# A change to a kernel

A Trainium2 kernel in Tile. Each change is traced through the code before it is run; then its result is given, and at the end why.

## The inputs

From the reference program:

~~~python
kernel_name = 'mk_adj_preln_d2_adj_128_7406d0'
~~~

The reference program's inputs, by name, type and shape:

~~~text
x: float32 [16, 1024, 128]
adj: float32 [16, 1024, 1024]
nodemask: int32 [16, 1024]
L0_gnn_Wq: float32 [128, 128]
L0_gnn_bq: float32 [128]
L0_gnn_Wk: float32 [128, 128]
L0_gnn_bk: float32 [128]
L0_gnn_Wv: float32 [128, 128]
L0_gnn_bv: float32 [128]
L0_gnn_Wo: float32 [128, 128]
L0_gnn_bo: float32 [128]
L1_gnn_Wr1: float32 [128, 128]
L1_gnn_Wx1: float32 [128, 128]
L1_gnn_b1: float32 [128]
L1_gnn_g1: float32 [128]
L1_gnn_be1: float32 [128]
L1_gnn_Wr2: float32 [128, 128]
L1_gnn_Wx2: float32 [128, 128]
L1_gnn_b2: float32 [128]
L1_gnn_g2: float32 [128]
L1_gnn_be2: float32 [128]
L1_gnn_Wr3: float32 [128, 128]
L1_gnn_Wx3: float32 [128, 128]
L1_gnn_b3: float32 [128]
L1_gnn_g3: float32 [128]
L1_gnn_be3: float32 [128]
L1_gnn_Wl: float32 [384, 128]
L1_gnn_bl: float32 [128]
~~~

## The kernel

This version passes the check below. Parts that the changes do not touch are left out, as marked.

~~~python
import math
from contextlib import ExitStack
from functools import partial
import concourse.bass as bass
import concourse.tile as tile
from concourse import mybir
from concourse.masks import make_identity, make_upper_triangular
from concourse._compat import with_exitstack
F32 = mybir.dt.float32
BF = mybir.dt.bfloat16
F16 = mybir.dt.float16
U8 = mybir.dt.uint8
I32 = mybir.dt.int32
AF = mybir.ActivationFunctionType
ALU = mybir.AluOpType
AX = mybir.AxisListType
PSUM = bass.MemoryType.PSUM
DRAM = bass.MemoryType.DRAM
P = 128
LN_EPS = 1e-5
BN_EPS = 1e-5
NORM_EPS = 1e-12
BIG = 1e30
ROUNDS = 7
def tri(k):
    return k * (k + 1) // 2
@with_exitstack
def swept(ctx: ExitStack, tc: tile.TileContext, t: dict, out: bass.AP, flag: bass.AP):
    nc = tc.nc
    x, adj, nodemask = t["x"], t["adj"], t["nodemask"]
    B, N, D = x.shape
    H = 8
    HD = D // H
    NB = N // P
    HB = NB // 2
    HN = N // 2
    const = ctx.enter_context(tc.tile_pool(name="const", bufs=1))
    dram = ctx.enter_context(tc.tile_pool(name="dram", bufs=1, space=DRAM))
    x1_d = [dram.tile([P, NB, D], F32, name=f"x1_d{b}") for b in range(B)]
    h0_d = [dram.tile([P, NB, D], F32, name=f"h0_d{b}") for b in range(B)]
    acc_d = [[dram.tile([P, NB, D], F32, name=f"acc_d{i}_{b}") for b in range(B)] for i in range(2)]
    aT_d = [[dram.tile([P, NB, HN], F32, name=f"aT_d{b}_{c}") for c in range(2)] for b in range(B)]
    ident = const.tile([P, P], F32, name="ident")
    make_identity(nc, ident)
    ident_bf = const.tile([P, P], BF, name="ident_bf")
    nc.vector.tensor_copy(ident_bf, ident)
    ones = const.tile([P, P], F32, name="ones")
    nc.vector.memset(ones, 1.0)
    ln_eps = const.tile([P, 1], F32, name="ln_eps")
    nc.vector.memset(ln_eps, LN_EPS)
    def bcast_vec(where, name):
        v = where.tile([P, D], F32, name=f"bc_{name}")
        nc.sync.dma_start(v, t[name].partition_broadcast(P))
        return v
    def mid(ap, n):
        return ap.unsqueeze(1).to_broadcast([P, n, ap.shape[-1]])
    def last(ap, d):
        return ap.unsqueeze(2).to_broadcast([P, ap.shape[-1], d])
    ones_bf = const.tile([P, P], BF, name="ones_bf")
    nc.vector.memset(ones_bf, 1.0)
    names = ["L0_gnn_bv", "L0_gnn_bo"] + [f"L1_gnn_b{i + 1}" for i in range(3)]
    bias3 = const.tile([P, len(names), D], BF, name="bias3")
    nc.vector.memset(bias3, 0.0)
    def biases():
        n = len(names)
        vecs = [shared.tile([1, n, D], F32, name=f"vecs{i}", tag="mr", bufs=4) for i in range(2)]
        for i, name in enumerate(names):
            nc.gpsimd.dma_start(vecs[0][:, i, :], t[name].rearrange("(o d) -> o d", o=1))
        pieces = [
            shared.tile([1, n, D], BF, name=f"pieces{i}", tag="xin" if i else "mr", bufs=3 if i else 4)
# ... lines 71 to 78 left out
        yield
    def start_with(ps_tile, i, rows=3):
        n = ps_tile.shape[1]
        nc.tensor.matmul(
            ps_tile.rearrange("p k d -> p (k d)"), ones_bf[:rows], bias3[:rows, i, :].unsqueeze(1).to_broadcast([rows, n, D]),
            start=True, stop=False,
        )
    mr_d = [dram.tile([P, NB, N], BF, name=f"mr_d{b}") for b in range(B)]
    kill = const.tile([P, B, NB], F32, name="kill")
    mf = const.tile([P, B * NB], F32, name="mf")
    shared = ctx.enter_context(tc.tile_pool(name="shared", bufs=1))
    def edges(L, b, c, queue, where):
        turn = ((L * B + b) * 2 + c) % 4
        aT = where.tile([P, NB, HN], F32, name=f"aT_{L}_{b}_{c}", tag=f"aT{turn}", bufs=1)
        queue.dma_start(aT, aT_d[b][c])
        mrs = []
        for h in range(2):
            mr = shared.tile([P, HB, HN], BF, name=f"mr_{L}_{b}_{c}_{h}", tag="mr", bufs=4)
            queue.dma_start(mr, mr_d[b][:, h * HB : (h + 1) * HB, c * HN : (c + 1) * HN])
            mrs.append(mr)
        return aT, mrs
    def masks(aT, mrs):
        def piece(h, j):
            part = aT[:, h * HB + j : h * HB + j + 2, :].rearrange("p j n -> p (j n)")
            nc.vector.scalar_tensor_tensor(
                part, mrs[h][:, j : j + 2, :].rearrange("p j n -> p (j n)"), 0.0, part, ALU.is_equal, ALU.mult
            )
        return [partial(piece, h, j) for h in range(2) for j in range(0, HB, 2)]
    mf2 = const.tile([P, B * NB], F32, name="mf2")
    bn_eps = const.tile([P, 1], F32, name="bn_eps")
    nc.vector.memset(bn_eps, BN_EPS)
    minus_half = const.tile([P, NB], F32, name="minus_half")
    nc.vector.memset(minus_half, -0.5)
    ps_s = ctx.enter_context(tc.tile_pool(name="ps_s", bufs=2, space=PSUM))
    ps_o = ctx.enter_context(tc.tile_pool(name="ps_o", bufs=1, space=PSUM))
    ps_m = ctx.enter_context(tc.tile_pool(name="ps_m", bufs=1, space=PSUM))
    ps_d = ctx.enter_context(tc.tile_pool(name="ps_d", bufs=1, space=PSUM))
    ahead = {}
    def first_part(p1):
        pool = p1.enter_context(tc.tile_pool(name="p1", bufs=2))
        one = p1.enter_context(tc.tile_pool(name="p1one", bufs=1))
        small = p1.enter_context(tc.tile_pool(name="p1small", bufs=4))
        xts = {}
        def load_x(b):
            if b < B and b not in xts:
                xts[b] = shared.tile([P, NB, D], F32, name=f"xt_{b}", tag="xin", bufs=3)
                nc.sync.dma_start(xts[b], x[b].rearrange("(k p) d -> p k d", p=P))
        turns = [(b, c, m) for b in range(B) for c in range(2) for m in range(NB)]
        tiles = {}
        def load(i, queue=nc.sync):
            if i >= len(turns):
                return
            b, c, m = turns[i]
            a = pool.tile([P, HB, P], F32, name=f"a_{b}_{c}_{m}", tag="a", bufs=3)
            queue.dma_start(
                a, adj[b, c * HN : (c + 1) * HN, m * P : (m + 1) * P].rearrange("(k p) m -> p k m", p=P)
            )
            tiles[i] = a
# ... lines 137 to 142 left out
        raw = pool.tile([P, 4, D], F32, name="raw", tag="kT")
        for i, name in enumerate(names):
            nc.sync.dma_start(raw[:, i, :], t[f"L0_gnn_{name}"])
        attn_w = one.tile([P, 4, D], F32, name="attn_w")
        wts = {name: attn_w[:, i, :] for i, name in enumerate(names)}
        bk = one.tile([P, 1], F32, name="bk")
        nc.sync.dma_start(bk, t["L0_gnn_bk"].rearrange("(d o) -> d o", o=1))
        own = one.tile([P, 2], F32, name="own")
# ... lines 151 to 156 left out
        bq = one.tile([P, 3], F32, name="bq")
        nc.sync.dma_start(bq[:, 2:3], t["L0_gnn_bq"].rearrange("(d o) -> d o", o=1))
        nr_i = shared.tile([B * NB, P], I32, name="nr_i", tag="ad", bufs=2)
        nc.sync.dma_start(nr_i, nodemask.rearrange("b (k p) -> (b k) p", p=P))
        def turn_weights():
            wps = ps_d.tile([P, 4, D], F32, name="wps", tag="d")
            for i in range(4):
                nc.tensor.transpose(wps[:, i, :], raw[:, i, :], ident)
            yield
            nc.vector.tensor_copy(attn_w, wps)
            nc.vector.tensor_tensor(bq[:, 0:2], own, bq[:, 2:3].to_broadcast([P, 2]), ALU.mult)
            yield
        def node_masks():
            nr_f = shared.tile([B * NB, P], F32, name="nr_f", tag="ad", bufs=2)
            nc.vector.tensor_copy(nr_f, nr_i)
            mps = ps_d.tile([P, 512], F32, name="mps", tag="d")
            nc.tensor.transpose(mps[:, : B * NB], nr_f, ident[: B * NB, : B * NB])
            nc.vector.tensor_copy(mf, mps[:, : B * NB])
            nc.vector.tensor_tensor(mf2, mf, mf, ALU.mult)
            nc.vector.tensor_scalar(
                kill.rearrange("p b k -> p (b k)"), mf, 0.0, -1e5, ALU.is_equal, ALU.mult
            )
        v1_both = shared.tile([P, 2, NB, H, 32], F32, name="v1_both", tag="aT2")
# ... lines 180 to 183 left out
        never = one.tile([P, P], BF, name="never")
        nc.vector.tensor_scalar(never, ident, -BIG, None, ALU.mult)
        signs = one.tile([P, NB, 2, B], F32, name="signs")
        zeros = one.tile([P, B * 2 * NB], F32, name="zeros")
        nothing = one.tile([P, 1], F32, name="nothing")
        nc.vector.memset(nothing, 0.0)
        eps8 = one.tile([P, 32], F32, name="eps8")
        nc.vector.memset(eps8, 0.0)
        nc.vector.memset(eps8[:, HD : HD + 1], 1e-8)
        rden = one.tile([P, B * 2, HB, H], BF, name="rden")
        def layer_norm_relu(dst, src, name, lo=0, hi=NB):
            st = shared.tile([P, NB, 6], F32, name=f"st_{name}_{lo}", tag="lnst", bufs=2)
            mv = shared.tile([P, NB, 2], F32, name=f"mv_{name}_{lo}", tag="lnmv", bufs=2)
# ... lines 197 to 203 left out
            rs = shared.tile([P, 2, NB], F32, name=f"rs_{name}_{lo}", tag="lnrs", bufs=2)
# ... lines 205 to 215 left out
        def prepare(b):
            yield False
            xt = xts.pop(b)
            h = shared.tile([P, NB, D], F32, name=f"h_{b}", tag="s", bufs=2)
            hT = shared.tile([P, N], F32, name=f"hT_{b}", tag="s", bufs=2)
            def turned(c, bank=(ps_m, "m")):
                pt = bank[0].tile([P, 512], F32, name=f"pt_{b}_{c}", tag=bank[1])
                for i in range(HB):
                    nc.tensor.transpose(pt[:, i * P : (i + 1) * P], h[:, c * HB + i, :], ident)
                yield "evict"
                nc.scalar.copy(hT[:, c * HN : (c + 1) * HN], pt[:, :HN])
            kT = pool.tile([P, N], F32, name=f"kT_{b}", tag="kT")
            def query(c, bank=(ps_m, "m")):
                pq = bank[0].tile([P, 512], F32, name=f"pq_{b}_{c}", tag=bank[1])
                nc.tensor.matmul(pq, wts["Wq"], hT[:, c * HN : (c + 1) * HN], start=True, stop=True)
                yield "evict"
                for g in range(2):
                    nc.scalar.activation(
                        qTs[c][:, g, :], pq, AF.Identity, bias=bq[:, g : g + 1], scale=own[:, g : g + 1]
                    )
            def key(c, bank=(ps_m, "m")):
                cc = slice(c * HN, (c + 1) * HN)
                pk = bank[0].tile([P, 512], F32, name=f"pk_{b}_{c}", tag=bank[1])
                nc.tensor.matmul(pk, wts["Wk"], hT[:, cc], start=True, stop=True)
                yield "evict"
                nc.scalar.activation(kT[:, cc], pk, AF.Identity, bias=bk)
            v1 = v1s[b % 2]
            def value(c, bank=(ps_m, "m")):
                pv = bank[0].tile([P, HB, D], F32, name=f"pv_{b}_{c}", tag=bank[1])
                start_with(pv, 0)
                for i in range(HB):
                    n = (c * HB + i) * P
                    nc.tensor.matmul(
                        pv[:, i, :], hT[:, n : n + P], wts["Wv"], start=False, stop=(i == HB - 1)
                    )
                yield "evict"
                nc.scalar.copy(
                    v1[:, c * HB : (c + 1) * HB, :, :HD], pv.rearrange("p k (h d) -> p k h d", d=HD)
                )
            if b == 0:
# ... lines 256 to 268 left out
                qTs = [pool.tile([P, 2, HN], F32, name=f"qT_{b}_0", tag="qT")]
# ... lines 270 to 276 left out
            else:
# ... lines 278 to 285 left out
                qTs = [pool.tile([P, 2, HN], F32, name=f"qT_{b}_0", tag="qT")]
# ... lines 287 to 293 left out
            qTs.append(pool.tile([P, 2, HN], F32, name=f"qT_{b}_1", tag="qT"))
            yield True
            yield from query(1)
        def conclude(b, c, acc, xt):
            yield False
            cx = small.tile([P, HB, H, HD], F32, name=f"cx_{b}_{c}", tag="cx", bufs=1)
            oTs = []
            for g in range(2):
                oT = small.tile([P, HN], F32, name=f"oT_{b}_{c}_{g}", tag="oT", bufs=2)
                nc.scalar.copy(oT, acc[g])
                oTs.append(oT)
            for g in range(2):
                yield True
                on = ps_m.tile([P, HB, 4, 32], F32, name=f"on_{b}_{c}_{g}", tag="m")
# ... lines 308 to 312 left out
                rd = small.tile([P, HB, 4], F32, name=f"rd_{b}_{c}_{g}", tag="rd", bufs=2)
# ... lines 314 to 319 left out
            pc = ps_m.tile([P, 512], F32, name=f"pc_{b}_{c}", tag="m")
# ... lines 321 to 325 left out
            cxT = small.tile([P, HN], F32, name=f"cxT_{b}_{c}", tag="oT", bufs=2)
            nc.scalar.copy(cxT, pc)
            yield True
            pr = ps_m.tile([P, HB, D], F32, name=f"pr_{b}_{c}", tag="m")
# ... lines 330 to 337 left out
            if c == 1:
                yield False
                nc.sync.dma_start(x1_d[b], xt)
                yield from layer_norm_relu(xt, xt, f"b{b}")
                nc.sync.dma_start(h0_d[b], xt)
        def begin_sage():
            yield False
            load_weights(0)
            load_weights(1)
            yield False
            fetch_h0(0)
            fetch_h0(1)
            for i in range(2):
                ys.append(shared.tile([P, NB, D + 1], F32, name=f"y_{i}", tag="xin", bufs=3))
                nc.gpsimd.memset(ys[i][:, :, D:], 1.0)
            hT = shared.tile([P, N], F32, name="h_0_0", tag="ad", bufs=2)
# ... lines 354 to 361 left out
        def fetch_first(b, queue):
            first_rows[b] = shared.tile([P, N], F32, name=f"ad_0_{b}", tag="mr", bufs=4)
            queue.dma_start(first_rows[b], adj[b, :P, :])
        beside = []
        def take_on(steps, at):
            beside.insert(at, [steps, next(steps)])
        def go_on_with(*kinds):
            for steps in beside[::-1] if kinds == ("first",) else beside:
                if steps[1] in kinds:
                    steps[1] = next(steps[0], None)
                    if steps[1] is None:
                        beside.remove(steps)
                    return
        def attention():
            late = None
            def values(acc, v1, m, g, es, ws):
                for j in range(4):
                    nc.tensor.matmul(
                        acc[g][32 * j : 32 * j + 32, :], v1[:, m, 2 * j + g, :],
                        ws[j // 2][:, j % 2, :], start=(m == 0), stop=False,
                    )
                for j in range(4):
                    nc.tensor.matmul(
                        acc[g][32 * j : 32 * j + 32, :], eps8,
                        es[j // 2][:, j % 2, :], start=False, stop=(m == NB - 1),
                    )
            def turn_over(i):
# ... lines 389 to 392 left out
                pa = ps_m.tile([P, 512], F32, name=f"pa_{b}_{c}_{m}", tag="m")
# ... lines 394 to 396 left out
                aT = pool.tile([P, 1, HN], F32, name=f"aT_{b}_{c}_{m}", tag="aT", bufs=3)
                nc.scalar.copy(aT[:, 0, :], pa)
                nc.sync.dma_start(aT_d[b][c][:, m, :], aT[:, 0, :])
                nomask = pool.tile([P, 4, HN], BF, name=f"nomask_{b}_{c}_{m}", tag="nomask", bufs=3)
                nc.scalar.activation(
                    nomask[:, 0, :], aT[:, 0, :], AF.Relu, bias=1.0, scale=-1e38, accum_out=zeros[:, i : i + 1]
                )
                for r in range(1, 4):
                    nc.sync.dma_start(nomask[: P - 32 * r, r, :], nomask[32 * r :, 0, :])
                    nc.sync.dma_start(nomask[P - 32 * r :, r, :], nomask[: 32 * r, 0, :])
                tiles[i] = (aT, nomask)
            first_turns = [turn_over(i) for i in range(2)]
            weights = turn_weights()
# ... lines 410 to 425 left out
            def scores(i, g):
                if made.get("of") == (i, g):
                    return made["scores"]
                b, c, m = turns[i]
                _, qTs, kT, _ = ready[b]
                nomask = tiles[i][1]
                mm = slice(m * P, (m + 1) * P)
                scs = [
                    ps_s.tile([P, 2, HN], F32, name=f"sc_{b}_{c}_{m}_{g}_{q}", tag="sc")
                    for q in range(2)
                ]
                for j in range(4):
                    for r in range(4):
                        rows, to = slice(32 * r, 32 * r + 32), 32 * ((r + j) % 4)
                        nc.tensor.matmul(
                            scs[j // 2][to : to + 32, j % 2, :], never[rows, rows], nomask[rows, j, :],
                            start=True, stop=False, tile_position=(32 * r, to),
                        )
                for j in range(4):
                    rows = slice(32 * j, 32 * j + 32)
                    nc.tensor.matmul(
                        scs[j // 2][:, j % 2, :], kT[rows, mm], qTs[c][rows, g, :],
                        start=False, stop=True, tile_position=(32 * j, 0),
                    )
                made["of"], made["scores"] = (i, g), scs
                return scs
            for i, (b, c, m) in enumerate(turns):
                if m == 0:
                    if c == 0:
                        xt, _, _, v1 = ready[b]
                    acc = [ps_o.tile([P, HN], F32, name=f"acc_{b}_{c}_{g}", tag=f"acc{g}") for g in range(2)]
# ... lines 457 to 464 left out
                for g in range(2):
                    scs = scores(i, g)
                    go_on_with(f"half {c}")
                    if g == 0:
# ... lines 469 to 480 left out
                    for q in range(2):
                        e = pool.tile([P, 2, HN], F32, name=f"e_{b}_{c}_{m}_{g}_{q}", tag="e", bufs=4)
                        nc.scalar.activation(e, scs[q], AF.Exp, scale=1.0 / math.sqrt(HD))
                        es.append(e)
                    go_on_with("evict by VectorE")
                    for q in range(2):
                        w = pool.tile([P, 2, HN], F32, name=f"w_{b}_{c}_{m}_{g}_{q}", tag="w", bufs=4)
# ... lines 488 to 490 left out
                    if m == 0 and g == 0 and i > 0:
                        take_on(conclude(*done), 1 if c == 0 else 0)
                        go_on_with(False)
                    go_on_with("evict")
                    if g == 0:
                        next(turning, None)
                    go_on_with(False)
                    if i + g + 1 < len(turns):
                        made["next"] = partial(scores, i + g, 1 - g)
# ... lines 500 to 505 left out
        upto = one.tile([P, P], BF, name="upto")
        make_upper_triangular(nc, upto, 1.0, diag=True)
        beyond = one.tile([P, P], BF, name="beyond")
        make_upper_triangular(nc, beyond, 1.0, diag=False)
        one_bf = one.tile([P, 1], BF, name="one_bf")
        nc.vector.memset(one_bf, 1.0)
        changed = one.tile([P, NB * B], F32, name="changed")
        MAGIC = 1.5 * 2.0**23
        def each(ap):
            return ap.unsqueeze(1).to_broadcast([P, B, P])
        def each_half(ap):
            return ap.unsqueeze(1).to_broadcast([P, B // 2, P])
        def twice(ap):
            return ap.unsqueeze(2).to_broadcast([P, B, 2])
        def over_rows(pairs):
            return pairs.unsqueeze(2).to_broadcast([P, B, P // 2, 2])
        def in_pairs(tile_):
            return tile_.rearrange("p b (i t) -> p b i t", t=2)
        def dilation():
            rks = [shared.tile([P, B // 2, N + 2], BF, name=f"rk{i}", tag=f"aT{i}") for i in range(2)]
            for rk in rks:
                nc.gpsimd.memset(rk[:, :, 0:2], 0)
            def rk(b, lo, hi):
                return rks[b // (B // 2)][:, b % (B // 2), lo:hi]
            blocks = {}
            def open_block(k):
                left = small.tile([P, B], F32, name=f"left_{k}", tag="left", bufs=2)
                right = signs[:, k, 1, :]
                if k == 0:
                    nc.vector.memset(left, 0.0)
                if k == NB - 1:
                    nc.vector.memset(right, 0.0)
                blocks[k] = (left, right, {}, {})
            def fetch(k, b):
                if k == 0:
                    if b not in first_rows:
                        fetch_first(b, nc.gpsimd)
                    blocks[0][2][b] = first_rows.pop(b)
                    return
                ad = shared.tile([P, N], F32, name=f"ad_{k}_{b}", tag="ad", bufs=2)
                nc.sync.dma_start(ad, adj[b, k * P : (k + 1) * P, :])
                blocks[k][2][b] = ad
# ... lines 548 to 567 left out
            def fetch_removed(k, b):
                if k > 0:
                    gl = shared.tile([P, N], BF, name=f"gl_{k}_{b}", tag="gl", bufs=2)
                    nc.sync.dma_start(gl[:, : k * P], mr_d[b][:, k, : k * P])
                    blocks[k][3][b] = gl
            def survive(k, b):
                if k > 0:
                    part = rk(b, 2, 2 + k * P)
                    nc.vector.scalar_tensor_tensor(
                        part, part, 0.0, blocks[k][3].pop(b)[:, : k * P], ALU.add, ALU.is_gt,
                        accum_out=blocks[k][0][:, b : b + 1],
                    )
            def last_two(k):
                for b in (B - 2, B - 1):
                    survive(k, b)
                    yield
# ... lines 584 to 592 left out
            for k in range(NB):
# ... lines 594 to 598 left out
                up = shared.tile([P, B, P], BF, name=f"up_{k}", tag="mr", bufs=4)
                go_on = shared.tile([P, B, P], BF, name=f"go_on_{k}", tag="mr", bufs=4)
# ... lines 601 to 606 left out
                w = shared.tile([P, B, P], F16, name=f"w_{k}", tag="mr", bufs=4)
# ... lines 608 to 619 left out
                valid = shared.tile([P, B, P], BF, name=f"valid_{k}", tag="mr", bufs=4)
                cs = small.tile([P, 6, B], F32, name=f"cs_{k}", tag="cs", bufs=2)
                total, most, half, onw, last1, prev = (cs[:, i, :] for i in range(6))
                for c, hb in enumerate(halves):
                    pd = ps_d.tile([P, B // 2, P], BF, name=f"pd_{k}_{c}", tag="d")
# ... lines 625 to 630 left out
                    else:
# ... lines 632 to 637 left out
                        end16 = small.tile([P, B, 2], F16, name=f"end16_{k}", tag="at16", bufs=2)
# ... lines 639 to 649 left out
                final = shared.tile([P, B, P], BF, name=f"final_{k}", tag="mr", bufs=4)
                nc.vector.tensor_tensor(in_pairs(final), in_pairs(w), over_rows(end16), ALU.is_equal)
                yield 1.3, 1
                hit = shared.tile([P, B, P], BF, name=f"hit_{k}", tag="mr", bufs=4)
                gone = vb = None
                parts = small.tile([P, 2, B], F32, name=f"parts_{k}", tag="parts", bufs=2)
# ... lines 656 to 659 left out
                for r in range(ROUNDS):
                    v = small.tile([P, 5, B], F32, name=f"v_{k}_{r}", tag="v", bufs=2)
# ... lines 662 to 676 left out
                    at16 = small.tile([P, B, 2], F16, name=f"at16_{k}_{r}", tag="at16", bufs=2)
                    nc.vector.scalar_tensor_tensor(at16, twice(high), -4096.0, twice(c), ALU.mult, ALU.add)
                    if r in full:
                        vb = small.tile([P, 2, B, 2], BF, name=f"vb_{k}_{r}", tag="vb", bufs=2)
# ... lines 681 to 688 left out
                    gone = ps_d.tile([P, 512], F32, name=f"gone_{k}_{r}", tag="d")
# ... lines 690 to 696 left out
                th = small.tile([P, 4, B], F32, name=f"th_{k}", tag="th", bufs=2)
# ... lines 698 to 717 left out
                for c, hb in enumerate(halves):
                    pd = ps_d.tile([P, B // 2, P], BF, name=f"pr_{k}_{c}", tag="d")
# ... lines 720 to 728 left out
                def known(b):
                    if k > 0 and b < B:
                        gms[b] = shared.tile([P, N], BF, name=f"gm_{k}_{b}", tag="gm", bufs=2)
                        nc.sync.dma_start(gms[b][:, :n0], mr_d[b][:, k, :n0])
                known(0)
                for i in range(B + 2):
                    b = i
                    if b < B:
                        wrs[b] = pool.tile([P, N], F16, name=f"wr_{k}_{b}", tag="wr", bufs=2)
# ... lines 738 to 741 left out
                    if 0 <= b:
                        pe = ps_d.tile([P, NB, P], BF, name=f"pe_{k}_{b}", tag="d")
                        for j in range(NB):
                            nc.tensor.transpose(pe[:, j, :], ers[b][:, j * P : (j + 1) * P], ident_bf)
                        ets[b] = pool.tile([P, NB, P], BF, name=f"et_{k}_{b}", tag="et", bufs=2)
# ... lines 747 to 752 left out
                    if 0 <= b < B:
                        er = ers[b] = pool.tile([P, N], BF, name=f"er_{k}_{b}", tag="er", bufs=3)
# ... lines 755 to 805 left out
        def judge():
            still = small.tile([P, 3], F32, name="still", bufs=1)
            nc.vector.tensor_reduce(still[:, 0:1], changed, AX.X, ALU.add)
            rd = rden.rearrange("p a i h -> p (a i h)")
            fits = pool.tile([P, B * NB * H], F32, name="fits", tag="kT")
# ... lines 811 to 820 left out
            pf = ps_m.tile([P, 512], F32, name="pf", tag="m")
            nc.tensor.matmul(pf[:, :2], ones, still[:, 0:2], start=True, stop=True)
            bad = small.tile([1, 2], F32, name="bad", bufs=1)
# ... lines 824 to 827 left out
    def bank(name, tag):
        if tag == "g":
            return ps_s.tile([P, 2, 512], F32, name=name, tag="sc")[:, 0, :]
        where, tag = banks[tag]
        return where.tile([P, 512], F32, name=name, tag=tag)
    places = [("Wr1", "Wx1", "Wr2", "Wx2"), ("Wr3", "Wx3", "Wl0", "Wl1"), ("Wl2", "bl")]
    wts = {}
    def load_weights(i):
        w4 = shared.tile([P, 4, D], F32, name=f"weights_{i}", tag="gl" if i < 2 else "gm", bufs=2)
        for j, name in enumerate(places[i]):
            wts[name] = w4[:, j, :]
            if name == "bl":
                nc.gpsimd.dma_start(wts[name], t["L1_gnn_bl"].partition_broadcast(P))
            elif name[:2] == "Wl":
                l = int(name[2])
                nc.gpsimd.dma_start(wts[name], t["L1_gnn_Wl"][l * P : (l + 1) * P, :])
            else:
                nc.gpsimd.dma_start(wts[name], t[f"L1_gnn_{name}"])
    ys = []
    def sums_so_far(L, b):
        prev = shared.tile([P, NB, D], F32, name=f"acc_{L}_{b}", tag="s", bufs=2)
        nc.gpsimd.dma_start(prev, x1_d[b] if L == 0 else acc_d[0][b])
        return prev
    def add_bias(b, prev):
        if b == 0:
            late["tb"] = shared.tile([P, NB, D], F32, name="tb", tag="xin", bufs=3)
        tb = late["tb"]
        for k0 in (0, HB):
            for k in range(k0, k0 + HB):
                nc.scalar.mul(tb[:, k, :], wts["bl"], mf[:, b * NB + k : b * NB + k + 1])
            yield
        nc.vector.tensor_tensor(prev, prev, tb, ALU.add)
        yield
    def output_part(L, b, c, hT, prev, tag):
        py = bank(f"py_{L}_{b}_{c}", tag).rearrange("p (k d) -> p k d", d=D)
# ... lines 863 to 875 left out
    def whole(steps):
        for _ in steps:
            pass
    h0s = {}
    def fetch_h0(b):
        if b < B:
            h0s[b] = shared.tile([P, NB, D], F32, name=f"h0in_{b}", tag="s", bufs=2)
            nc.gpsimd.dma_start(h0s[b], h0_d[b])
    def incoming_first(L, b, c, hT, tag="n"):
        pt = bank(f"ht_{b}_{c}", tag)
        for i in range(HB):
            nc.tensor.transpose(pt[:, i * P : (i + 1) * P], h0s[b][:, c * HB + i, :], ident)
        yield "evict"
        nc.scalar.copy(hT[:, c * HN : (c + 1) * HN], pt)
    def incoming(L, b, c, hT, affine):
        if L == 0:
            whole(incoming_first(L, b, c, hT))
        else:
            cc = slice(c * HN, (c + 1) * HN)
            nc.scalar.activation(hT[:, cc], hTs[b][:, cc], AF.Identity, bias=affine[:, 1:2], scale=affine[:, 0:1])
    def given(L, b, c, hT, tag="n"):
        pn = bank(f"pn_{L}_{b}_{c}", tag).rearrange("p (k d) -> p k d", d=D)
        for i in range(HB):
            n = (c * HB + i) * P
            nc.tensor.matmul(pn[:, i, :], hT[:, n : n + P], wts[f"Wr{L + 1}"], start=True, stop=True)
        yield "evict"
        nc.scalar.copy(ys[b % 2][:, c * HB : (c + 1) * HB, :D], pn)
    def nodes(L, b, c, hT, aT):
# ... lines 904 to 912 left out
        def evict():
            mine = late["pool"].tile([P, HB, D], F32, name=f"mine_{L}_{b}_{c}", tag="mine")
            nc.scalar.copy(mine, own)
            return mine
        mine = evict() if late else None
        pg = ps_s.tile([P, 2, 512], F32, name=f"pg_{L}_{b}_{c}", tag="sc")
# ... lines 919 to 936 left out
        o = pool.tile([P, HB, D], F32, name=f"o_{L}_{b}_{c}", tag="o")
# ... lines 938 to 943 left out
        sq = pool.tile([P, HB, D], F32, name=f"sq_{L}_{b}_{c}", tag="sq")
        nc.scalar.activation(sq, o, AF.Square)
        yield "scaled"
        f = small.tile([P, HB], F32, name=f"f_{L}_{b}_{c}", tag="f")
# ... lines 948 to 967 left out
    def fetch(i):
        if i < len(turns) and i not in ahead:
            ahead[i] = edges(*turns[i], nc.sync, shared if i % 4 < 3 else late["pool"])
    def go(steps, *names):
        for name in names:
            assert next(steps) == name
    late = {}
    hTs = []
    def move_in():
        late["pool"] = ctx.enter_context(tc.tile_pool(name="p2", bufs=2))
        fetch(3)
        for b in range(B):
            hTs.append(late["pool"].tile([P, N], F32, name=f"hT{b}", bufs=1))
        late["small"] = ctx.enter_context(tc.tile_pool(name="p2small", bufs=3))
        load_weights(2)
        norms = late["norms"] = late["small"].tile([P, 3, 2], F32, name="norms", bufs=1)
        for i in range(3):
            nc.gpsimd.dma_start(norms[:, i, 0:1], t[f"L1_gnn_g{i + 1}"].rearrange("(d o) -> d o", o=1))
            nc.gpsimd.dma_start(norms[:, i, 1:2], t[f"L1_gnn_be{i + 1}"].rearrange("(d o) -> d o", o=1))
        late["rdeg"] = late["small"].tile([P, B * NB], F32, name="rdeg", bufs=1)
    def new_stats(L):
        late["stats"] = late["small"].tile([P, 2 * B, 6], F32, name=f"stats{L}", tag="stats", bufs=2)
# ... lines 990 to 993 left out
    ):
# ... lines 995 to 997 left out
        nothing = lambda: None
        for L in range(3):
            if L > 0:
                new_stats(L)
                hT = shared.tile([P, N], F32, name=f"h_{L}_0", tag="ad", bufs=2)
# ... lines 1003 to 1008 left out
            for b in range(B):
                more = b + 1 < B
                if more:
                    hTn = shared.tile([P, N], F32, name=f"h_{L}_{b + 1}", tag="ad", bufs=2)
# ... lines 1013 to 1101 left out
            mv = late["small"].tile([P, 3], F32, name=f"mv{L}", tag="mv", bufs=2)
            nc.vector.bn_aggr(mv[:, 0:2], late["stats"])
            affine = late["small"].tile([P, 2], F32, name=f"affine{L}", tag="affine", bufs=2)
# ... lines 1105 to 1114 left out
        for i in range(B // 4):
            tile_ = (shared if i < 3 else late["pool"]).tile([P, 4, NB, D], F32, name=f"outs_{i}", tag=f"aT{i}", bufs=1)
# ... lines 1117 to 1120 left out
        def come(b):
            if b < B:
                hs[b] = shared.tile([P, N], F32, name=f"h_3_{b}", tag=("ad", "xin")[b % 2], bufs=2 + b % 2)
                for c in range(2):
                    incoming(3, b, c, hs[b], affine)
        def products(b):
            if b % 4 < 2:
                both = ps_s.tile([P, 2, 512], F32, name=f"py_3_{b}", tag="sc")
# ... lines 1129 to 1140 left out
        def add(b, k, py):
            nc.vector.scalar_tensor_tensor(
                outs[b // 4][:, b % 4, k, :], py, mf2[:, b * NB + k : b * NB + k + 1], outs[b // 4][:, b % 4, k, :],
                ALU.mult, ALU.add,
            )
        def leave(b, c):
            nc.sync.dma_start(
                out[b, c * HN : (c + 1) * HN].rearrange("(k p) d -> p k d", p=P),
                outs[b // 4][:, b % 4, c * HB : (c + 1) * HB, :],
            )
        def finish(b, tmp):
            part = outs[b // 4][:, b % 4, mine:, :]
            nc.vector.tensor_tensor(part, part, tmp, ALU.add)
            leave(b, 1)
        come(0)
        come(1)
        before = None
        for b in range(B):
# ... lines 1159 to 1165 left out
            tmp = late["pool"].tile([P, NB - mine, D], F32, name=f"tmp_{b}", tag="mine")
# ... lines 1167 to 1174 left out
def walked(ctx: ExitStack, tc: tile.TileContext, t: dict, out: bass.AP):
    nc = tc.nc
    x, adj, nodemask = t["x"], t["adj"], t["nodemask"]
    B, N, D = x.shape
    H = 8
    HD = D // H
    NB = N // P
    HB = NB // 2
    HN = N // 2
    NTRI = tri(NB)
    const = ctx.enter_context(tc.tile_pool(name="g_const", bufs=1))
    dram = ctx.enter_context(tc.tile_pool(name="g_dram", bufs=1, space=DRAM))
    x1_d = [dram.tile([P, NB, D], F32, name=f"x1_d{b}") for b in range(B)]
    h0_d = [dram.tile([P, NB, D], F32, name=f"h0_d{b}") for b in range(B)]
    acc_d = [[dram.tile([P, NB, D], F32, name=f"acc_d{i}_{b}") for b in range(B)] for i in range(2)]
    adjT_d = [[dram.tile([P, NB, HN], F32, name=f"adjT_d{b}_{c}") for c in range(2)] for b in range(B)]
    ident = const.tile([P, P], F32, name="ident")
    make_identity(nc, ident)
    ident_bf = const.tile([P, P], BF, name="ident_bf")
    nc.vector.tensor_copy(ident_bf, ident)
    ones = const.tile([P, P], F32, name="ones")
    nc.vector.memset(ones, 1.0)
    ln_eps = const.tile([P, 1], F32, name="ln_eps")
    nc.vector.memset(ln_eps, LN_EPS)
    def bcast_vec(where, name):
        v = where.tile([P, D], F32, name=f"bc_{name}")
        nc.sync.dma_start(v, t[name].partition_broadcast(P))
        return v
    def mid(ap, n):
        return ap.unsqueeze(1).to_broadcast([P, n, ap.shape[-1]])
    def last(ap, d):
        return ap.unsqueeze(2).to_broadcast([P, ap.shape[-1], d])
    bv_bc, bo_bc = bcast_vec(const, "L0_gnn_bv"), bcast_vec(const, "L0_gnn_bo")
    mh = ctx.enter_context(tc.tile_pool(name="g_mh", bufs=B))
    mtri = [mh.tile([P, NTRI * P], U8, name=f"mtri{b}", tag="mh") for b in range(B)]
    kill = const.tile([B, N], BF, name="kill")
    mf = const.tile([P, B * NB], F32, name="mf")
    with ExitStack() as p1:
        pool = p1.enter_context(tc.tile_pool(name="g_p1", bufs=2))
        one = p1.enter_context(tc.tile_pool(name="g_p1one", bufs=1))
        small = p1.enter_context(tc.tile_pool(name="g_p1small", bufs=4))
        ps_s = p1.enter_context(tc.tile_pool(name="g_ps_s", bufs=2, space=PSUM))
        ps_t = p1.enter_context(tc.tile_pool(name="g_ps_t", bufs=1, space=PSUM))
        ps_o = p1.enter_context(tc.tile_pool(name="g_ps_o", bufs=1, space=PSUM))
        ps_m = p1.enter_context(tc.tile_pool(name="g_ps_m", bufs=1, space=PSUM))
        nm_i = pool.tile([B, N], I32, name="nm_i", tag="xin")
        nc.sync.dma_start(nm_i, nodemask)
        nc.vector.tensor_scalar(kill, nm_i, 0.0, -1e5, ALU.is_equal, ALU.mult)
        nr_i = small.tile([B * NB, P], I32, name="nr_i", bufs=1)
        nc.sync.dma_start(nr_i, nodemask.rearrange("b (k p) -> (b k) p", p=P))
        nr_f = small.tile([B * NB, P], F32, name="nr_f", bufs=1)
        nc.vector.tensor_copy(nr_f, nr_i)
        mps = ps_m.tile([P, 512], F32, name="mps", tag="m")
# ... lines 1228 to 1230 left out
        for name in ("Wq", "Wk", "Wv", "Wo"):
            raw = small.tile([P, D], F32, name=f"raw_{name}", tag="cx", bufs=2)
            nc.sync.dma_start(raw, t[f"L0_gnn_{name}"])
            wps = ps_m.tile([P, 512], F32, name=f"wps_{name}", tag="m")
            nc.tensor.transpose(wps[:, :D], raw, ident)
            wts[name] = one.tile([P, D], F32, name=name)
            nc.vector.tensor_copy(wts[name], wps[:, :D])
        bq = one.tile([P, 1], F32, name="bq")
        bk = one.tile([P, 1], F32, name="bk")
        for name, v in (("bq", bq), ("bk", bk)):
            nc.sync.dma_start(v, t[f"L0_gnn_{name}"].rearrange("(d o) -> d o", o=1))
        own = one.tile([P, H], F32, name="own")
# ... lines 1243 to 1245 left out
        v1 = one.tile([P, NB, H, 32], F32, name="v1")
        nc.vector.memset(v1, 0.0)
        nc.vector.memset(v1[:, :, :, HD : HD + 1], 1.0)
        def layer_norm_relu(dst, src, name):
            st = small.tile([P, 3, NB], F32, name=f"st_{name}", tag="lnst", bufs=2)
# ... lines 1251 to 1253 left out
            sq = pool.tile([P, NB, D], F32, name=f"sq_{name}", tag="s", bufs=3)
# ... lines 1255 to 1261 left out
        def attention():
            for b in range(B):
                xt = pool.tile([P, NB, D], F32, name=f"xt_{b}", tag="xin")
                nc.sync.dma_start(xt, x[b].rearrange("(k p) d -> p k d", p=P))
                h = pool.tile([P, NB, D], F32, name=f"h_{b}", tag="s", bufs=3)
                layer_norm_relu(h, xt, f"a{b}")
                nc.gpsimd.tensor_tensor(xt, xt, mid(bo_bc, NB), ALU.add)
                hT = pool.tile([P, N], F32, name=f"hT_{b}", tag="nomask")
                for c in range(2):
                    pt = ps_m.tile([P, 512], F32, name=f"pt_{b}_{c}", tag="m")
# ... lines 1272 to 1275 left out
                qT = one.tile([P, N], F32, name=f"qT_{b}", tag="qT")
                kT = one.tile([P, N], F32, name=f"kT_{b}", tag="kT")
                for dst, w, v in ((qT, wts["Wq"], bq), (kT, wts["Wk"], bk)):
                    for c in range(2):
                        pq = ps_m.tile([P, 512], F32, name=f"pq_{b}_{c}", tag="m")
# ... lines 1281 to 1287 left out
                for c in range(2):
                    pv = ps_m.tile([P, 512], F32, name=f"pv_{b}_{c}", tag="m")
# ... lines 1290 to 1302 left out
                for k in range(NB):
                    at = pool.tile([P, N], F32, name=f"at_{b}_{k}", tag="at")
                    nc.sync.dma_start(at, adj[b, k * P : (k + 1) * P, :])
                    nomask = pool.tile([P, N], F32, name=f"nomask_{b}_{k}", tag="nomask")
                    nc.vector.tensor_scalar(nomask, at, 0.0, -BIG, ALU.is_equal, ALU.mult)
                    zs = small.tile([P, H], F32, name=f"zs_{b}_{k}", tag="zs")
                    qm = pool.tile([P, H, P], F32, name=f"qm_{b}_{k}", tag="qm")
# ... lines 1310 to 1312 left out
                    po = ps_o.tile([P, 2, P], F32, name=f"po_{b}_{k}", tag="po")
                    for hh in range(H):
                        g, r = hh // 4, 32 * (hh % 4)
                        sc = ps_s.tile([P, N], F32, name=f"sc_{b}_{k}_{hh}", tag="sc")
# ... lines 1317 to 1324 left out
                        s = pool.tile([P, N], F32, name=f"s_{b}_{k}_{hh}", tag="s", bufs=3)
                        mn = small.tile([P, 1], F32, name=f"mn_{b}_{k}_{hh}", tag="mn")
# ... lines 1327 to 1333 left out
                        pt = ps_t.tile([P, NB, P], F32, name=f"pw_{b}_{k}_{hh}", tag="pw")
                        for j in range(NB):
                            nc.tensor.transpose(pt[:, j, :], s[:, j * P : (j + 1) * P], ident)
                        wT = pool.tile([P, NB, P], F32, name=f"wT_{b}_{k}_{hh}", tag="wT")
# ... lines 1338 to 1343 left out
                    oT = small.tile([P, 2, P], F32, name=f"oT_{b}_{k}", tag="oT", bufs=2)
                    nc.scalar.copy(oT, po)
                    on = ps_m.tile([P, H, 32], F32, name=f"on_{b}_{k}", tag="m")
# ... lines 1347 to 1350 left out
                    den = small.tile([P, H], F32, name=f"den_{b}_{k}", tag="den")
# ... lines 1352 to 1355 left out
                    cx = small.tile([P, D], F32, name=f"cx_{b}_{k}", tag="cx", bufs=2)
# ... lines 1357 to 1359 left out
                    pc = ps_m.tile([P, 512], F32, name=f"pc_{b}_{k}", tag="m")
                    nc.tensor.transpose(pc[:, :P], cx, ident)
                    cxT = small.tile([P, P], F32, name=f"cxT_{b}_{k}", tag="cxT", bufs=2)
                    nc.scalar.copy(cxT, pc[:, :P])
                    pr = ps_m.tile([P, 512], F32, name=f"pr_{b}_{k}", tag="m")
# ... lines 1365 to 1367 left out
                h0 = pool.tile([P, NB, D], F32, name=f"h0_{b}", tag="s", bufs=3)
# ... lines 1369 to 1371 left out
        def dilation():
            dg = one.tile([B, P, P + 2], U8, name="dg")
            nc.vector.memset(dg, 0)
            for k in range(NB):
                n0 = k * P
                n1 = n0 + P
                rk = one.tile([P, B, N + 1], U8, name=f"rk_{k}", tag="rk")
                nc.vector.memset(rk[:, :, 0:1], 0)
                cnt = small.tile([P, 2, B], F32, name=f"cnt_{k}", tag="cnt", bufs=2)
                nc.vector.memset(cnt, 0.0)
                low = slice(tri(k) * P, tri(k) * P + n0)
                for b in range(B):
                    ad = pool.tile([P, N], F32, name=f"ad_{k}_{b}", tag="rows", bufs=3)
# ... lines 1385 to 1400 left out
                pc = ps_m.tile([P, 512], F32, name=f"pcnt_{k}", tag="m")
                for i in range(2):
                    nc.tensor.transpose(pc[:B, i * P : (i + 1) * P], cnt[:, i, :], ident)
                left = small.tile([B, P], F32, name=f"left_{k}", tag="left", bufs=2)
                nc.vector.tensor_scalar(left, pc[:B, :P], 2.0, 1.0, ALU.mult, ALU.add)
                right = small.tile([B, P], F32, name=f"right_{k}", tag="right", bufs=2)
# ... lines 1407 to 1409 left out
                th = small.tile([B, 3, P], F32, name=f"th_{k}", tag="th", bufs=2)
                for n in range(P):
                    w = small.tile([B, P + 1], F32, name=f"w_{k}_{n}", tag="w", bufs=2)
# ... lines 1413 to 1415 left out
                    z = small.tile([B, 1], F32, name=f"z_{k}_{n}", tag="z")
# ... lines 1417 to 1419 left out
                    y = small.tile([B, 1], F32, name=f"y_{k}_{n}", tag="y")
# ... lines 1421 to 1436 left out
                pth = ps_m.tile([P, 512], F32, name=f"pth_{k}", tag="m")
                for i in range(3):
                    nc.tensor.transpose(pth[:, i * B : (i + 1) * B], th[:, i, :], ident[:B, :B])
                thn = small.tile([P, 3, B], F32, name=f"thn_{k}", tag="thn", bufs=2)
# ... lines 1441 to 1443 left out
                for b in range(B):
                    wr = pool.tile([P, N], F32, name=f"wr_{k}_{b}", tag="rows", bufs=3)
# ... lines 1446 to 1454 left out
                    er = pool.tile([P, N], BF, name=f"er_{k}_{b}", tag="er")
# ... lines 1456 to 1459 left out
                    pe = ps_m.tile([P, NB, P], BF, name=f"pe_{k}_{b}", tag="m")
# ... lines 1461 to 1477 left out
    const = ctx.enter_context(tc.tile_pool(name="g_const2", bufs=1))
    wts = {}
    for name in ("Wr1", "Wx1", "Wr2", "Wx2", "Wr3", "Wx3"):
        wts[name] = const.tile([P, D], F32, name=name)
        nc.sync.dma_start(wts[name], t[f"L1_gnn_{name}"])
    wl = const.tile([P, 3, D], F32, name="wl")
# ... lines 1484 to 1486 left out
    bn_eps = const.tile([P, 1], F32, name="bn_eps")
    nc.vector.memset(bn_eps, BN_EPS)
    deg = const.tile([P, B * NB, 2], F32, name="deg")
    nc.vector.memset(deg, 0.0)
    rdeg = const.tile([P, B * NB], F32, name="rdeg")
    mf2 = const.tile([P, B * NB], F32, name="mf2")
    nc.vector.tensor_tensor(mf2, mf, mf, ALU.mult)
    pool = ctx.enter_context(tc.tile_pool(name="g_p2", bufs=2))
    small = ctx.enter_context(tc.tile_pool(name="g_p2small", bufs=3))
    ps = ctx.enter_context(tc.tile_pool(name="g_p2ps", bufs=1, space=PSUM))
    hs = [None] * B
    def dilated(b, c):
        aT = pool.tile([P, NB, HN], F32, name=f"aT0_{b}_{c}", tag="aT", bufs=3)
        for i in range(c * HB, (c + 1) * HB):
            ad = pool.tile([P, N], F32, name=f"adj_{b}_{i}", tag="ad", bufs=3)
# ... lines 1502 to 1504 left out
            if i + 1 < NB:
                pm = ps.tile([P, NB, P], BF, name=f"pm_{b}_{i}", tag="m")
# ... lines 1507 to 1518 left out
            pt = ps.tile([P, NB, P], F32, name=f"pt_{b}_{i}", tag="t")
# ... lines 1520 to 1525 left out
    def transposed(h, name):
        hT = pool.tile([P, N], F32, name=f"hT_{name}", tag="hT")
        for c in range(2):
            pt = ps.tile([P, 512], F32, name=f"phT_{name}_{c}", tag="m")
            for i in range(HB):
                nc.tensor.transpose(pt[:, i * P : (i + 1) * P], h[:, c * HB + i, :], ident)
            nc.scalar.copy(hT[:, c * HN : (c + 1) * HN], pt[:, :HN])
        return hT
    def output_part(L, b, hT):
        prev = pool.tile([P, NB, D], F32, name=f"acc_{L}_{b}", tag="acc")
        nc.sync.dma_start(prev, x1_d[b] if L == 0 else acc_d[L - 1][b])
        cols = slice(b * NB, (b + 1) * NB)
        if L == 0:
            tb = pool.tile([P, NB, D], F32, name=f"tb_{b}", tag="h0in")
            nc.gpsimd.tensor_tensor(tb, mid(bl_bc, NB), last(mf[:, cols], D), ALU.mult)
            nc.gpsimd.tensor_tensor(prev, prev, tb, ALU.add)
        for c in range(2):
            py = ps.tile([P, HB, D], F32, name=f"py_{L}_{b}_{c}", tag="y")
# ... lines 1544 to 1546 left out
            yt = pool.tile([P, HB, D], F32, name=f"yt_{L}_{b}_{c}", tag="yt")
# ... lines 1548 to 1555 left out
    def normalised(L, b, gr):
        h = hs[b]
        nc.vector.tensor_tensor(h, h, mid(gr, NB), ALU.mult)
        nc.gpsimd.tensor_tensor(h, h, mid(vec[f"be{L + 1}"], NB), ALU.add)
        return h
    mbf = {}
    gr = None
    for L in range(3):
        wr, wx, bias = wts[f"Wr{L + 1}"], wts[f"Wx{L + 1}"], vec[f"b{L + 1}"]
        psum_m = ps.tile([P, HB * D], F32, name=f"psum_m{L}", tag="stat")
        for b in range(B):
            cols = slice(b * NB, (b + 1) * NB)
            if L == 0:
                h = pool.tile([P, NB, D], F32, name=f"h0in_{b}", tag="h0in")
                nc.sync.dma_start(h, h0_d[b])
                mbf[b] = pool.tile([P, NTRI * P], BF, name=f"mbf_{b}", tag="mbf", bufs=1)
# ... lines 1572 to 1577 left out
            else:
                aTs = []
                for c in range(2):
                    aT = pool.tile([P, NB, HN], F32, name=f"aT_{L}_{b}_{c}", tag="aT", bufs=3)
# ... lines 1582 to 1587 left out
            gT = pool.tile([P, N], F32, name=f"gT_{L}_{b}", tag="gT")
            for c in range(2):
                pg = ps.tile([P, 512], F32, name=f"pg_{L}_{b}_{c}", tag="g")
# ... lines 1591 to 1595 left out
            if L == 0:
                hs[b] = mh.tile([P, NB, D], F32, name=f"hs{b}", tag="mh")
            for c in range(2):
                pa = ps.tile([P, HB, D], F32, name=f"pa_{L}_{b}_{c}", tag="a")
                pb = ps.tile([P, HB, D], F32, name=f"pb_{L}_{b}_{c}", tag="b")
# ... lines 1601 to 1605 left out
                o = pool.tile([P, HB, D], F32, name=f"o_{L}_{b}_{c}", tag="o")
# ... lines 1607 to 1609 left out
                sq = pool.tile([P, HB, D], F32, name=f"sq_{L}_{b}_{c}", tag="sq")
                nc.scalar.activation(sq, o, AF.Square)
                f = small.tile([P, HB], F32, name=f"f_{L}_{b}_{c}", tag="f")
# ... lines 1613 to 1627 left out
        mean = small.tile([P, D], F32, name=f"mean{L}", tag="mean", bufs=1)
        nc.vector.tensor_reduce(mean, psum_m.rearrange("p (k d) -> p d k", d=D), AX.X, ALU.add)
        nc.vector.tensor_scalar(mean, mean, 1.0 / (B * N), None, ALU.mult)
        psum_v = ps.tile([P, HB * D], F32, name=f"psum_v{L}", tag="stat")
        for b in range(B):
            nc.vector.tensor_tensor(hs[b], hs[b], mid(mean, NB), ALU.subtract)
            for c in range(2):
                sq = pool.tile([P, HB, D], F32, name=f"vq_{L}_{b}_{c}", tag="sq")
# ... lines 1636 to 1643 left out
        gr = small.tile([P, D], F32, name=f"gr{L}", tag="gr", bufs=2)
# ... lines 1645 to 1652 left out
def adj_attention_then_dilated_sage(ctx: ExitStack, tc: tile.TileContext, t: dict, out: bass.AP):
    nc = tc.nc
    flags = ctx.enter_context(tc.tile_pool(name="flags", bufs=1))
    flag = flags.tile([1, 1], I32, name="flag")
    swept(tc, t, out, flag)
    again = nc.values_load(
        flag[0:1, 0:1], min_val=0, max_val=1, skip_runtime_bounds_check_because="a comparison: 0 or 1"
    )
    with tc.If(again > 0):
        walked(tc, t, out)
def kernel(**inputs):
# ... lines 1664 to 1668 left out
    for name, a in inputs.items():
        a = np.ascontiguousarray(a)
        arrays[f"in_{name}"] = a
        aps[name] = nc.dram_tensor(f"in_{name}", a.shape, mybir.dt.from_np(a.dtype), kind="ExternalInput").ap()
    out = nc.dram_tensor("out_0", inputs["x"].shape, F32, kind="ExternalOutput").ap()
# ... lines 1674 to 1678 left out
~~~

## The check

Each version is built for the chip and then run in the instruction-level simulator with its race detector on. The run must end, and the outputs must be finite and agree with the reference within bounds. A version can fail by a data race, a semaphore race, a deadlock, NaN or inf, wrong values, a read of memory that it has not written, or a refusal by the build. The simulator fills memory that was never written with NaN and refuses most reads of bytes that still belong to an earlier tile. Tile gives a tile its slot at its first write; tiles of one tag take their slots in the order in which the code first writes them, while other ready work may be reordered; a deadlock over slots is found when the kernel is built.

## Change 1, to the kernel above

~~~diff
--- before.py
+++ after.py
@@ -429,7 +429,6 @@
                 b, c, m = turns[i]
                 _, qTs, kT, _ = ready[b]
                 nomask = tiles[i][1]
-                mm = slice(m * P, (m + 1) * P)
                 scs = [
                     ps_s.tile([P, 2, HN], F32, name=f"sc_{b}_{c}_{m}_{g}_{q}", tag="sc")
                     for q in range(2)
@@ -441,12 +440,14 @@
                             scs[j // 2][to : to + 32, j % 2, :], never[rows, rows], nomask[rows, j, :],
                             start=True, stop=False, tile_position=(32 * r, to),
                         )
-                for j in range(4):
-                    rows = slice(32 * j, 32 * j + 32)
-                    nc.tensor.matmul(
-                        scs[j // 2][:, j % 2, :], kT[rows, mm], qTs[c][rows, g, :],
-                        start=False, stop=True, tile_position=(32 * j, 0),
-                    )
+                for q in range(4):
+                    for j in range(4):
+                        rows, to = slice(32 * j, 32 * j + 32), 32 * ((q + j) % 4)
+                        nc.tensor.matmul(
+                            scs[j // 2][to : to + 32, j % 2, :],
+                            kT[rows, m * P + to : m * P + to + 32], qTs[c][rows, g, :],
+                            start=False, stop=True, tile_position=(32 * j, to),
+                        )
                 made["of"], made["scores"] = (i, g), scs
                 return scs
             for i, (b, c, m) in enumerate(turns):
~~~

### Trace

1. The diff, hunk by hunk.
- Hunk 1 removes `mm = slice(m * P, (m + 1) * P)` from `scores`. It is an index only.
- Hunk 2 replaces four score matmuls (K = 32, 128 output partitions, tile `(32 * j, 0)`) with sixteen (K = 32, 32 output partitions, tile `(32 * j, to)`). It touches `scs` (pool `ps_s`, tag `"sc"`, PSUM), `kT` and `qTs[c]` (SBUF). No tile, pool or semaphore is added.

2. Is `mm` still used? In the printed `scores` its only use was `kT[rows, mm]`, which hunk 2 removes. The name was local to `scores`. Parts of `attention` are left out, but they cannot see a local of the inner function. Closed.

3. Sizes. `query` writes `pq`, a `[P, 512]` tile, from `hT[:, c * HN : (c + 1) * HN]`, so HN = 512, N = 1024, NB = 8, HB = 4. `raw[:, i, :]` is transposed against the 128-wide `ident`, so D = 128. Each `scs[q]` is `[P, 2, 512]` fp32, 4096 bytes per partition, two banks. `scs[j // 2][:, j % 2, :]` is one whole bank. So j names the bank: j = 0, 1 in `scs[0]`, j = 2, 3 in `scs[1]`.

4. Does the new `q` disturb anything? The earlier `for q in range(2)` sits in a list comprehension and has its own scope. The `q` in `attention` belongs to the outer function. `made["of"]` uses `(i, g)` only. No clash.

5. The new loop by hand, as (row tile, bank, output partitions), with `to = 32 * ((q + j) % 4)`.
- q = 0: (0, bank 0, 0–31), (32, bank 1, 32–63), (64, bank 2, 64–95), (96, bank 3, 96–127).
- q = 1: (0, bank 0, 32–63), (32, bank 1, 64–95), (64, bank 2, 96–127), (96, bank 3, 0–31).
- q = 2: banks 0–3 take `to` = 64, 96, 0, 32.
- q = 3: banks 0–3 take `to` = 96, 0, 32, 64.
Each bank j receives all four quadrants exactly once, always from row tile `32 * j`.

6. Are the values the same? Before, output partition p of bank j was the product of `kT[rows, m * P + p]` with `qTs[c][rows, g, :]`. Now partition `to + u` comes from column `m * P + to + u`, the same column. For m = 0, `to` = 0 the columns are 0–31. For m = 3, `to` = 64 they are 448–479. For m = 7, `to` = 96 they are 992–1023, the end of `kT`, which is `[P, N]`. The arithmetic is unchanged and in bounds.

7. Who writes the bytes read? `key` writes `kT[:, cc]` for each half and `query` writes `qTs[c][:, g, :]`. The sixteen matmuls together read the same bytes as the four did, under the same names, from the same place in the program.

8. Are the operands legal? The Trainium skill, "TensorE: Matmul & The Clock Gate", states that the tile's row must equal the start partition of both SBUF operands and its column the start partition of the output, at 0, 32, 64 or 96. Both `kT[rows, ...]` and `qTs[c][rows, g, :]` start at `32 * j`. The output starts at `to`. The position is `(32 * j, to)`. The output has 512 fp32 columns, one bank. Both inputs are F32 as before. An fp32 matmul with a 32-column tile is a new form: the printed uses at output offset `32 * j` in `values` have fp32 operands with 32 stationary columns, and the mask loop has 32×32 tiles in BF. Whether fp32 adds a limit on 32×32 tiles, the Trainium skill does not say.

9. Written-bits. The mask matmul has `start=True` on `scs[j // 2][to : to + 32, j % 2, :]` with `to = 32 * ((r + j) % 4)`. Each bank × quadrant gets exactly one such start, which clears only that quadrant's bits and sets them on all 512 columns. The new matmul on that bank × quadrant has `start=False` and adds. Each group is now one start and one stop. No start falls between them. The sums are right.

10. Neighbours on TensorE. Just before the new loop stand the sixteen mask matmuls, as (row tile `32 * r`, bank j, quadrant `(r + j) % 4`):
- bank 0: quadrants 0, 1, 2, 3 from rows 0, 32, 64, 96.
- bank 1: quadrants 1, 2, 3, 0 from rows 0, 32, 64, 96.
- bank 2: quadrants 2, 3, 0, 1.
- bank 3: quadrants 3, 0, 1, 2.
Among themselves they use different row tiles in one bank, but each in its own quadrant.

11. Do a mask write and a new write meet in one bank × quadrant from different row tiles? The mask writes bank j, quadrant `(r + j) % 4`, from row tile r. The score write lands on the same place when q = r, from row tile j. The row tiles agree only for q = j, four of sixteen cases. Examples:
- bank 1, quadrant 1: mask from row 0 (issue 5), score from row 32 (issue 18).
- bank 3, quadrant 3: mask from row 0 (issue 13), score from row 96 (issue 20).
- bank 3, quadrant 2: mask from row 96 (issue 16), score from row 96. This one agrees.
So twelve pairs are writes of different row tiles to the same bytes.

12. What differed before? The old score matmuls also came from row tile `32 * j`, but with a tile 32 rows by 128 columns, another tiling than the mask's 32×32. The Trainium skill, "PSUM — Partial Sum Buffer", records the collision for two TensorE writes from different row tiles of one tiling mode into one bank × quadrant, and quotes the vendor that software must synchronise row tiles on a bank. The change puts mask and score matmuls into one tiling mode, 32×32, which is exactly the stated condition. The old code stood outside it.

13. Does anything order those pairs? Both loops are issued back to back on `nc.tensor`, with no yield, no other engine's step and no wait between them. Tile gives two TensorE instructions on one tile queue order only. The tensor page of step 8 says matmuls start and end in program order, yet it also shows that tiles on different row groups run at once, a few nanoseconds apart in start, with sixteen tiles overlapping in one span. Issues 13 and 20 lie seven apart. They use array tiles (0, 96) and (96, 96), which are distinct. Their 512-column streams can overlap in bank 3, quadrant 3. No printed line prevents it.

14. One doubt remains: the mask operands are BF and the score operands F32, and whether that change of dtype separates the two streams the Trainium skill does not say. The verdict does not rest on it.

15. Remaining places. The reader `nc.scalar.activation(e, scs[q], AF.Exp, ...)` is on another engine, and Tile makes it wait for all writers of `scs[q]`. Slot use of `"sc"` is unchanged. The removed block carried no wait of its own beyond those on `kT` and `qTs`, which the new matmuls inherit.

16. Weighing. Indices, coverage, written-bits and tile positions close. A refusal of the fp32 32×32 tile is possible but has no stated rule behind it. The unordered pair of step 11 exists in every call of `scores`, from the first, i = 0, g = 0. The forecast is a PSUM bank conflict between mask and score matmuls of different row tiles, reported as a data race.

Verdict before the run: it fails with a data race (chance of passing: 36 in 100).

### Result

The version failed with a data race.

~~~text
PsumBankConflict: PSUM bank conflict (core 0): PE WRITE(sc_0_0_0_0_0_392) and the earlier PE WRITE(sc_0_0_0_0_0_392) both use PSUM bank 1, partitions 32-63, and nothing orders them: the earlier instruction is PE instruction #28 and engine PE is only synchronized with PE instructions through #18. PSUM collision: two Tensor Engine matmuls from different row tiles (stationary operands at SBUF partitions 0 and 32, tiling mode 32x32) write the same PSUM bank quadrant (partitions 32-63 and 32-63) without ordering. The PE array runs different row tiles of one tiling mode concurrently; on trn2 this is NRT error 1004 (PSUM_COLLISION) at 4 or more fp32 columns per matmul and silently wrong sums at 1-2 columns.
Prior Instruction I-398 :  PE Matmult wait:S[DMAHW5_49]>=32 out=[dt.float32@sc_0_0_0_0_0_392_set+33280:[[1024, 32], [1, 512]]] in=[dt.bfloat16@nomask_0_0_0_292_set+512:[[2048, 32], [1, 512]], dt.bfloat16@never_261_set:[[128, 32], [1, 32]]] start_tensor_calc=True stop_tensor_calc=False tile_size=(32, 32) tile_position=(0, 32) ldweights=False 
Current Instruction I-411 :  PE Matmult out=[dt.float32@sc_0_0_0_0_0_392_set+33280:[[1024, 32], [1, 512]]] in=[dt.float32@qT_0_0_374_set+32768:[[1024, 32], [1, 512]], dt.float32@kT_0_302_set+32800:[[1024, 32], [1, 32]]] start_tensor_calc=False stop_tensor_calc=True tile_size=(32, 32) tile_position=(32, 32) 
~~~

## Trying a fix

Step 11 found it: its pair of issues 5 and 18 is I-398, tile (0, 32), and I-411, tile (32, 32), both on bank 1, partitions 32-63. The mask must also reach bank `j` from row tile `32 * j`; slot `r` of `nomask` holds the needed rows there.

~~~diff
--- before.py
+++ after.py
@@ -436,8 +436,8 @@
                 for j in range(4):
                     for r in range(4):
-                        rows, to = slice(32 * r, 32 * r + 32), 32 * ((r + j) % 4)
+                        rows, to = slice(32 * j, 32 * j + 32), 32 * ((r + j) % 4)
                         nc.tensor.matmul(
-                            scs[j // 2][to : to + 32, j % 2, :], never[rows, rows], nomask[rows, j, :],
-                            start=True, stop=False, tile_position=(32 * r, to),
+                            scs[j // 2][to : to + 32, j % 2, :], never[rows, rows], nomask[rows, r, :],
+                            start=True, stop=False, tile_position=(32 * j, to),
                         )
                 for q in range(4):
~~~

Slot `r` at partitions `32 * j` holds original rows `32 * ((j + r) % 4)`, exactly `to`, so the mask values stay. All eight writes into bank `j` now come from row tile `32 * j`, and each quadrant still gets one start before its score. The same sixteen blocks of `nomask` are read. No tile or space is added. The remaining risk is a later conflict or a rule on fp32 32x32 tiles hidden by the first stop. Chance of passing: 90 in 100.

The patched version passed the check.

The pass confirms that the mask and score writes no longer collide and that the values agree, though the patched version was not run on a chip. The patch cures the fault and keeps all sixteen score tiles. It gives up the four row tiles among each bank's consecutive mask matmuls. "must also reach" is too strong: a wait between the writes would also order them. The printed code shows no other place to mend.

## Why change 1 failed

The rule comes from the message and agrees with the Trainium skill, "PSUM — Partial Sum Buffer": different row tiles of one tiling mode run concurrently, and software must order their writes to one bank × quadrant. The mask lines also stand in the passing kernel. There the score matmuls wrote 128 partitions, likely a different tiling mode and so outside the rule. At 512 fp32 columns a chip would be harmed, error 1004 by both sources (not run on a chip).

The trace in hindsight. Step 8 has a false sentence: an fp32 matmul with a 32-column tile was not a new form, since the `eps8` matmuls in `values` already are one; only the fp32 tile of 32 rows by 32 columns was new. The forecast does not rest on it. Step 16 says too much with "every call of `scores`": a call that finds its scores already made returns before any matmul. Steps 11 and 12 decided it and hold: step 11 lists the reported pair as its first example, and step 12 names the shared 32×32 tiling mode. Its claim about the old tiling was an inference that the kernel's pass supports. The build accepted the fp32 32×32 tile, and the patched version passed with it, which settles the doubt of step 8 for the check. The result settles step 14 for the checker, which flagged a bfloat16 and a float32 matmul as one mode; the chip side is not run.

To carry over. When a change alters the tile size or tile position of matmuls that write a PSUM bank, list every TensorE write per bank × quadrant with its row tile, the unchanged neighbours included. Writes of one tiling mode to the same bank × quadrant must share a row tile or have a wait or an explicit drain between them.
